# A change to a kernel

A Trainium2 kernel in Tile. Each change is traced through the code before it is run; then its result is given, and at the end why.

## The inputs

From the reference program:

~~~python
kernel_name = 'mk_gps_d1_gnn_r16_424d7e'
~~~

The reference program's inputs, by name, type and shape:

~~~text
x: float32 [3125, 512]
src: int32 [53125]
dst: int32 [53125]
L0_gnn_w_self: float32 [512, 512]
L0_gnn_w_neigh: float32 [512, 512]
L0_gnn_bias: float32 [512]
L0_gnn_gamma: float32 [512]
L0_gnn_beta: float32 [512]
L0_mix_Wq: float32 [512, 512]
L0_mix_Wk: float32 [512, 512]
L0_mix_Wv: float32 [512, 512]
L0_mix_Wo: float32 [512, 512]
L0_mix_omega_q: float32 [64, 64]
L0_mix_omega_k: float32 [64, 64]
L0_ffn_gate_w: float32 [512, 8]
L0_ffn_gate_b: float32 [8]
L0_ffn_w1: float32 [8, 512, 1024]
L0_ffn_b1: float32 [8, 1024]
L0_ffn_w2: float32 [8, 1024, 512]
L0_ffn_b2: float32 [8, 512]
~~~

## The kernel

This version passes the check below. Parts that the changes do not touch are left out, as marked.

~~~python
from contextlib import ExitStack, nullcontext
import concourse.bass as bass
import concourse.tile as tile
from concourse import mybir
from concourse._compat import with_exitstack
from concourse.masks import make_identity
F32 = mybir.dt.float32
F32R = mybir.dt.float32r
F16 = mybir.dt.float16
I32 = mybir.dt.int32
AF = mybir.ActivationFunctionType
OP = mybir.AluOpType
AX = mybir.AxisListType
ET = mybir.EngineType
P = 128
N = 3125
D = 512
NT = 25
# ... lines 19 to 27 stand in the diff
CH = 416
NEP = CH * P
BN = 32
NBK = -(-N // BN)
CB = 5
WIN = CB * P
TABR = NP + P
E, F = 8, 1024
FC = F // P
SL = 256
MAXB = -(-N // SL)
CAP = MAXB * SL
CT = CAP // P
NB = (2 * N + E * (SL - 1)) // SL
ND = NB - E
# ... lines 43 to 47 left out
@with_exitstack
def gps_layer(ctx, tc, x, ed, dstr, first, sorts, src_c, dst_c, wsT, wnT, bias, gamma, beta, wq, wk, wv, wo,
              om_q, om_k, gate_w, gate_b, w1, b1, w2, b2, out):
    nc = tc.nc
    PSUM = bass.MemoryType.PSUM
    consts = ctx.enter_context(tc.tile_pool(name="consts", bufs=1))
# ... lines 54 to 61 stand in the diff
    def rows(ap, t, n=1):
        return ap[t * P:(t + n) * P, :].rearrange("(t p) d -> p t d", p=P)
    def iota(shape, name, pattern, base=0, mult=0, dt=F32, pool=consts):
        t = pool.tile(shape, dt, name=name)
        nc.gpsimd.iota(t, pattern=pattern, base=base, channel_multiplier=mult,
                       allow_small_or_imprecise_dtypes=True)
        return t
    def low(dst, s, hi):
        nc.vector.tensor_sub(dst, s, hi.bitcast(F32))
    def mm3(o, a, b, first=True, last=True):
        (ah, al), (bh, bl) = a, b
        nc.tensor.matmul(o, ah, bh, start=first, stop=False)
        nc.tensor.matmul(o, ah, bl, start=False, stop=False)
        nc.tensor.matmul(o, al, bh, start=False, stop=last)
    ident = consts.tile([P, P], F32, name="ident")
    make_identity(nc, ident)
    eps = consts.tile([P, 1], F32, name="eps")
    nc.vector.memset(eps, LN_EPS)
    ones = consts.tile([P, P], F32, name="ones")
    nc.vector.memset(ones, 1.0)
    one16 = consts.tile([P, 2], F16, name="one16")
    nc.vector.memset(one16, 1.0)
    iot = iota([P, 2 * P], "iot", [[1, 2 * P]])
    diff = iota([P, P], "diff", [[1, P]], mult=-1)
    pair = {}
    for nm, om in (("q", om_q), ("k", om_k)):
        pair[nm] = consts.tile([P, P], F32, name="pair_" + nm)
# ... lines 89 to 98 stand in the diff
    for i in range(4):
        va = consts.tile([P, H, HD + 1], F32, name=f"va{i}")
        nc.vector.memset(va[:, :, HD:], 1.0)
        vas.append(va)
    bc = {}
    for name, v, n in (("bias", bias, D), ("gamma", gamma, D), ("beta", beta, D), ("gate_b", gate_b, E)):
        bc[name] = consts.tile([P, n], F32, name="bc_" + name)
        nc.scalar.dma_start(bc[name], v.to_broadcast([P, n]))
    w_g = consts.tile([P, KC, E], F32, name="w_g")
    nc.scalar.dma_start(w_g, gate_w.rearrange("(k p) f -> p k f", p=P))
    win = consts.tile([P, NBK, CB, 2], I32, name="win")
    lg = consts.tile([P, NT, E], F32, name="lg")
    table = consts.tile([P, E * CT], F32, name="table")
    run = consts.tile([P, E], F32, name="run")
    nc.vector.memset(run, 0.0)
    table_i = consts.tile([P, E * CT], I32, name="table_i")
    plan = consts.tile([P, ND, 2], I32, name="plan")
# ... lines 116 to 127 stand in the diff
        nc.scalar.activation(rs[:, :n], mv[:, :n, 1], AF.Sqrt, bias=eps)
        nc.vector.reciprocal(rs[:, :n], rs[:, :n])
        nc.vector.scalar_tensor_tensor(of[:, :n], mv[:, :n, 0], -1.0, rs[:, :n], op0=OP.mult, op1=OP.mult)
        return rs, of
    def normed(dst, s, st, i=0):
        rs, of = st
# ... lines 134 to 152 stand in the diff
        return hi, lo
    bad_i = small.tile([1, 2], I32, name="bad_i", bufs=1)
    lo_i = small.tile([NBK, 1], I32, name="lo_i", bufs=1)
    with tc.tile_pool(name="find", bufs=1) as xp:
        def wide(name, dt=F32):
            return stream.tile([P, D], dt, name=name, tag="s")
        heads = wide("heads", I32)[:NBK, :CH]
        nc.scalar.dma_start(heads, first.to_broadcast([NBK, CH]))
        headf = wide("headf")[:NBK, :CH]
        nc.vector.tensor_copy(headf, heads)
        ds = wide("ds", I32)[:, :CH + 1]
        nc.scalar.dma_start(ds, sorts)
        df = wide("df")[:, :CH + 1]
        nc.vector.tensor_copy(df, ds)
# ... lines 167 to 169 left out
        nc.vector.scalar_tensor_tensor(junk, df[:, 1:], 0.0, df[:, :CH], op0=OP.add, op1=OP.is_lt, accum_out=bad)
        starts = []
        for u in range(2):
            edge = iota([NBK, 1], f"edge{u}", [[0, 1]], base=u * BN, mult=BN, pool=xp)
            ch = xp.tile([NBK, 1], F32, name=f"ch{u}")
            nc.vector.tensor_scalar(junk[:NBK], headf, edge, None, op0=OP.is_lt, op1=OP.add, accum_out=ch)
            nc.vector.tensor_scalar(ch, ch, -1.0, 0.0, op0=OP.add, op1=OP.max)
            ci = xp.tile([NBK, 1], I32, name=f"ci{u}")
            nc.vector.tensor_copy(ci, ch)
            pt, pf = [v[:NBK, u * P:(u + 1) * P] for v in (part, partf)]
            nc.gpsimd.indirect_dma_start(out=pt, out_offset=None, in_=dstr[:, :],
                                         in_offset=bass.IndirectOffsetOnAxis(ap=ci[:, 0:1], axis=0))
            nc.vector.tensor_copy(pf, pt)
            inn = xp.tile([NBK, 1], F32, name=f"inn{u}")
            nc.vector.tensor_scalar(junk[:NBK, :P], pf, edge, None, op0=OP.is_lt, op1=OP.add, accum_out=inn)
            st = xp.tile([NBK, 1], F32, name=f"st{u}")
            nc.vector.scalar_tensor_tensor(st, ch, float(P), inn, op0=OP.mult, op1=OP.add)
            starts.append(st)
        full = xp.tile([NBK, 1], F32, name="full")
        nc.vector.tensor_sub(full, starts[1], starts[0])
        nc.vector.tensor_scalar(full, full, float(WIN), None, op0=OP.is_gt)
        nc.vector.tensor_add(bad[:NBK], bad[:NBK], full)
        pb = mm("pb")
        nc.tensor.matmul(pb[:, :2], ones, bad.to_broadcast([P, 2]), start=True, stop=True)
        nc.vector.tensor_copy(bad_i, pb[:1, :2])
        means = iota([NBK, 1], "means", [[0, 1]], base=NEP + WIN, mult=WIN, pool=xp)
        nc.vector.tensor_sub(means, means, starts[0])
        nc.vector.scalar_tensor_tensor(means, pb[:NBK, :1], 0.0, means, op0=OP.is_gt, op1=OP.mult)
        nc.vector.tensor_add(lo_i, means, starts[0])
# ... lines 199 to 222 stand in the diff
            zero = stream.tile([P, D], F32, name="zero", tag="s")
            nc.vector.memset(zero, 0.0)
            for r in range(0, TABR, P):
                nc.sync.dma_start(tab[r:r + P, :], zero)
            before = ep.tile([P, P], F32, name="before")
            nc.vector.tensor_scalar(before, diff, 0.0, None, op0=OP.is_lt)
            spare = iota([P, 1], "spare", [[0, 1]], base=NP, mult=1, pool=ep)
            count = mm("count")
            for c in range(CH):
# ... lines 232 to 236 left out
                nc.sync.dma_start(drow, dstr[c:c + 1, :].to_broadcast([P, P]))
                dc = ep.tile([P, 1], F32, name="dc")
                nc.vector.tensor_copy(dc, dst)
                same = ep.tile([P, P], F16, name="same")
                nc.vector.tensor_scalar(same, drow, dc, None, op0=OP.is_equal)
                junk = ep.tile([P, P], F32, name="junk")
                seen = ep.tile([P, 1], F32, name="seen")
                nc.vector.scalar_tensor_tensor(junk, drow, dc, before, op0=OP.is_equal, op1=OP.mult,
# ... lines 245 to 247 left out
                nc.vector.scalar_tensor_tensor(to, seen, 0.0, to, op0=OP.is_gt, op1=OP.mult)
# ... lines 249 to 256 left out
                nc.vector.tensor_scalar(hi_f, hi_f, 1.0 / P, None, op0=OP.mult)
                oh_l = ep.tile([P, P], F16, name="oh_l")
                nc.vector.tensor_scalar(oh_l, iot[:, :P], lo_f, None, op0=OP.is_equal)
                oh_h = ep.tile([P, NT], F16, name="oh_h")
                nc.vector.tensor_scalar(oh_h, iot[:, :NT], hi_f, None, op0=OP.is_equal)
                got = stream.tile([P, 2 * D], F16, name="got", tag="s")
                nc.gpsimd.indirect_dma_start(
                    out=got, out_offset=None, in_=xh_d[:, :],
                    in_offset=bass.IndirectOffsetOnAxis(ap=src[:, 0:1], axis=0))
                pr = mm("pr")
                nc.tensor.matmul(pr, same, got[:, :D], start=True, stop=False)
                nc.tensor.matmul(pr, same, got[:, D:], start=False, stop=True)
                nc.tensor.matmul(count[:, :NT], oh_l, oh_h, start=(c == 0), stop=(c == CH - 1))
                sums = stream.tile([P, D], F32, name="sums", tag="s")
                nc.scalar.copy(sums, pr)
                nc.gpsimd.indirect_dma_start(
                    out=tab[:, :], out_offset=bass.IndirectOffsetOnAxis(ap=row[:, 0:1], axis=0),
                    in_=sums, in_offset=None, compute_op=OP.add)
            rc = ep.tile([P, NT], F32, name="rcs")
            nc.vector.tensor_scalar(rc, count[:, :NT], 1.0, None, op0=OP.max)
            nc.vector.reciprocal(rc, rc)
            for t in range(NT):
                av = stream.tile([P, D], F32, name="avg", tag="s")
                nc.sync.dma_start(av, tab[t * P:(t + 1) * P, :])
                nc.vector.tensor_scalar(av, av, rc[:, t:t + 1], None, op0=OP.mult)
                rb = stream.tile([P, 2 * D], F16, name="rb2", tag="s")
# ... lines 283 to 508 stand in the diff
    lower = iota([P, E, E], "lower", [[-1, E], [1, E]], pool=routep)
    nc.vector.tensor_scalar(lower, lower, 0.0, None, op0=OP.is_lt)
    after = routep.tile([P, P], F32, name="after")
    nc.vector.tensor_scalar(after, diff, 0.0, None, op0=OP.is_gt)
    tokf = iota([P, NT], "tokf", [[P, NT]], mult=1, pool=routep)
    real = routep.tile([P, NT], F32, name="real")
    nc.vector.tensor_scalar(real, tokf, float(N), None, op0=OP.is_lt)
    tok1 = routep.tile([P, NT], F32, name="tok1")
    nc.vector.scalar_tensor_tensor(tok1, tokf, 1.0, real, op0=OP.add, op1=OP.mult)
    ebase = iota([P, E], "ebase", [[CAP, E]], pool=routep)
    routed = []
    def route(t0, n):
        rp = routep
        ts = slice(t0, t0 + n)
        def tl(shape, name, dt=F32):
            return rp.tile([P, RB * shape], dt, name=name, bufs=1)[:, :n * shape]
# ... lines 525 to 530 left out
        nc.vector.tensor_tensor(gt4, L[:, :, None, :].to_broadcast(shape4), L[:, :, :, None].to_broadcast(shape4), op=OP.is_gt)
        nc.vector.tensor_tensor(eq4, L[:, :, None, :].to_broadcast(shape4), L[:, :, :, None].to_broadcast(shape4), op=OP.is_equal)
        nc.vector.tensor_mul(eq4, eq4, lower[:, None, :, :].to_broadcast(shape4))
        nc.vector.tensor_add(gt, gt, eq)
        rank = v3(tl(E, "rank"))
        nc.vector.tensor_reduce(rank, gt4, AX.X, OP.add)
        realb = real[:, ts, None].to_broadcast([P, n, E])
        tmp = v3(tl(E, "rtmp"))
# ... lines 539 to 571 left out
        nc.vector.tensor_scalar(key, pos, float(SL), float(E), op0=OP.is_ge, op1=OP.mult)
# ... lines 573 to 580 left out
        rec = rp.tile([P, RB, 8], F32, name="rec", bufs=2)
        nc.vector.memset(rec[:, :n, :], 0.0)
        nc.vector.tensor_copy(rec[:, :n, TOK], tokf[:, ts])
        slot = [tl(1, "slot0"), tl(1, "slot1")]
        for i, (fg, fe) in enumerate(((GLO, ELO), (GHI, EHI))):
            for o, s in ((rec[:, :n, fg], ge), (rec[:, :n, fe], iot[:, None, :E].to_broadcast([P, n, E])), (slot[i], pos)):
                nc.vector.tensor_mul(tmp, lh[i], s)
                nc.vector.tensor_reduce(o, tmp, AX.X, OP.add)
        nc.vector.scalar_tensor_tensor(rec[:, :n, PLO], rec[:, :n, ELO], -float(CAP), slot[0], op0=OP.mult, op1=OP.add)
        nc.sync.dma_start(rows(xr_d, t0, n)[:, :, D:], rec[:, :n, :])
        pT = mm("pT")
        for i in range(2):
# ... lines 593 to 598 left out
            nc.vector.tensor_scalar(col, col, 1.0 / P, None, op0=OP.mult)
            for j in range(n):
                ohl = rp.tile([P, P], F32R, name="ohl", bufs=2)
                nc.vector.tensor_scalar(ohl, iot[:, :P], lane[:, j:j + 1], None, op0=OP.is_equal)
                tv = rp.tile([P, 2 * P], F32R, name="tv", bufs=2)
                nc.vector.tensor_scalar(tv, iot, col[:, j:j + 1], tok1[:, t0 + j:t0 + j + 1], op0=OP.is_equal, op1=OP.mult)
                nc.tensor.matmul(pT[:, :2 * P], ohl, tv, start=(i == 0 and j == 0), stop=(i == 1 and j == n - 1))
        if routed:
            nc.vector.tensor_add(table, table, pT[:, :E * CT])
        else:
# ... lines 609 to 631 stand in the diff
    nc.vector.tensor_tensor(need, run[:, :, None].to_broadcast([P, E, MAXB - 1]), need, op=OP.is_gt)
    nx = routep.tile([P, E], F32, name="nx")
    nc.vector.tensor_reduce(nx, need, AX.X, OP.add)
    ends = routep.tile([P, E], F32, name="ends")
    nc.vector.tensor_copy(ends[:, 0:1], nx[:, 0:1])
# ... lines 637 to 639 left out
    nc.gpsimd.iota(past, pattern=[[1, ND], [0, E - 1]], base=0, channel_multiplier=0,
                   allow_small_or_imprecise_dtypes=True)
    shape = [P, ND, E - 1]
    nc.vector.tensor_tensor(past, past, ends[:, None, :E - 1].to_broadcast(shape), op=OP.is_ge)
    nc.gpsimd.iota(eid[:, :E], pattern=[[1, E]], base=0, channel_multiplier=0,
                   allow_small_or_imprecise_dtypes=True)
    nc.vector.tensor_reduce(eid[:, E:], past, AX.X, OP.add)
    nc.vector.tensor_mul(past, past, nx[:, None, :E - 1].to_broadcast(shape))
    ej = routep.tile([P, ND], F32, name="ej")
    nc.vector.tensor_reduce(ej, past, AX.X, OP.add)
    nc.vector.tensor_sub(ej, iota([P, ND], "nth", [[1, ND]], base=1, pool=routep), ej)
# ... lines 651 to 653 left out
    nc.vector.tensor_scalar(pl3[:, :, 1], eid[:, E:], float(CT), None, op0=OP.mult)
    nc.vector.scalar_tensor_tensor(pl3[:, :, 1], ej, float(SL // P), pl3[:, :, 1], op0=OP.mult, op1=OP.add)
    nc.vector.memset(later[:, 0:1], float((E - 1) * SL))
    nc.vector.tensor_scalar(later[:, 1:], ends[:, :E - 1], float(SL), float((E - 1) * SL), op0=OP.mult, op1=OP.add)
# ... lines 658 to 661 left out
    main.close()
    with tc.tile_pool(name="ffn", bufs=2) as fp, tc.tile_pool(name="ps4", bufs=2, space=PSUM) as ps:
        pace = []
        def block(b):
            if b < E:
                we, c1_s, c2_s = slice(b, b + 1), slice(b, b + 1), slice(b, b + 1)
                tk = table_i[:, b * CT:b * CT + 2]
            else:
# ... lines 670 to 672 left out
                we = bass.ds(e, 1)
                tk = fp.tile([P, 2], I32, name="tk")
                nc.sync.dma_start(tk, t_d[:, bass.ds(tcol, 2)])
            tf = fp.tile([P, 2], F32, name="tf")
            nc.vector.tensor_copy(tf, tk)
            ti = fp.tile([P, 2], I32, name="ti")
            nc.vector.tensor_scalar(ti, tf, -1.0, 0.0, op0=OP.add, op1=OP.max)
            xb = fp.tile([P, 2, XW], F32, name="xb")
            for s in range(2):
                nc.gpsimd.indirect_dma_start(out=xb[:, s, :], out_offset=None, in_=xr_d[:, :],
# ... lines 683 to 689 stand in the diff
                hi = fp.tile([P, 1024], F32R, name="wt_hi", bufs=10)
                lo = fp.tile([P, 1024], F32R, name="wt_lo", bufs=10)
                a = src.shape[1]
                load = nc.sync.dma_start(raw.rearrange("p (a b) -> p a b", a=a), src)
                nc.scalar.copy(hi, raw)
                low(lo, raw, hi)
                pace.append(load)
                return [u.rearrange("p (a b) -> p a b", a=a) for u in (hi, lo)]
            a1 = [piece(w1[we].rearrange("o (k p) f -> p (o k) f", p=P)[:, :, i * 256:(i + 1) * 256])
                  for i in range(FC // 2)]
            xh = fp.tile([P, KC, SL], F32R, name="xh")
            xl = fp.tile([P, KC, SL], F32R, name="xl")
            for k in range(0, KC, 2):
                pt = ps.tile([P, 2, SL], F32, name="pte")
                for u in range(2):
                    for s in range(2):
                        nc.tensor.transpose(pt[:, u, s * P:(s + 1) * P], xb[:, s, (k + u) * P:(k + u + 1) * P], ident)
                nc.scalar.copy(xh[:, k:k + 2, :], pt)
                low(xl[:, k:k + 2, :], pt, xh[:, k:k + 2, :])
            rc = xb[:, :, D:]
            v = fp.tile([P, 8, 2], F32, name="v")
            me = eid[:, b:b + 1]
            nc.vector.tensor_scalar(v[:, 0, :], rc[:, :, ELO], me, None, op0=OP.is_equal)
            nc.vector.tensor_scalar(v[:, 1, :], rc[:, :, EHI], me, None, op0=OP.is_equal)
            at = fp.tile([P, 2, E], F32, name="at")
            nc.vector.tensor_tensor(at, iot[:, None, :E].to_broadcast([P, 2, E]),
# ... lines 716 to 732 left out
            z = fp.tile([P, 2, D], F32, name="z")
            for s in range(2):
                nc.gpsimd.indirect_dma_start(out=z[:, s, :], out_offset=None, in_=z_d[:NP + b * SL, :],
                                             in_offset=bass.IndirectOffsetOnAxis(ap=zi[:, s:s + 1], axis=0))
            hh = fp.tile([P, FC, SL], F32R, name="hh")
            hl = fp.tile([P, FC, SL], F32R, name="hl")
            for f in range(0, FC, 2):
                ph = ps.tile([P, 2, SL], F32, name="phe")
                h = fp.tile([P, 2, SL], F32, name="he")
                wh, wl = a1[f // 2]
                for u in range(2):
                    for k in range(KC):
                        sl = slice(u * P, (u + 1) * P)
                        mm3(ph[:, u, :], (wh[:, k, sl], wl[:, k, sl]), (xh[:, k, :], xl[:, k, :]), k == 0, k == KC - 1)
                    nc.scalar.activation(h[:, u, :], ph[:, u, :], AF.Relu, bias=c1[:, f + u:f + u + 1])
                nc.scalar.copy(hh[:, f:f + 2, :], h)
                low(hl[:, f:f + 2, :], h, hh[:, f:f + 2, :])
            py = [ps.tile([P, D], F32, name=f"pye{s}") for s in range(2)]
            for i in range(FC // 2):
                wh, wl = piece(w2[we].rearrange("o (k p) f -> p (o k) f", p=P)[:, 2 * i:2 * i + 2, :])
                for u in range(2):
                    f = 2 * i + u
                    for s in range(2):
                        sl = slice(s * P, (s + 1) * P)
                        mm3(py[s], (hh[:, f, sl], hl[:, f, sl]), (wh[:, u, :], wl[:, u, :]), f == 0, f == FC - 1)
            y = fp.tile([P, 2, D], F32, name="y")
# ... lines 759 to 765 stand in the diff
        for b in range(E + SURE):
            block(b)
        left = nc.values_load(more[0:1, 0:1], min_val=0, max_val=ND)
        for b0 in range(E + SURE, NB, 2):
            with tc.If(left > b0 - E):
# ... lines 771 to 776 stand in the diff
    from concourse.bass_utils import run_bass_kernel_spmd
    def given(name):
        return np.asarray(inputs[name])
    x = np.zeros((NP, D), np.float32)
    x[:N] = given("x")
    ed = np.zeros((NEP + WIN + NBK * WIN, 2), np.int32)
    ed[:, 1] = NP - 1
    own = ed[NEP + WIN:].reshape(NBK, WIN, 2)[:, :BN]
    own[:, :, 1] = np.arange(NBK * BN).reshape(NBK, BN)
# ... lines 786 to 790 left out
    arrays = {
# ... lines 792 to 794 left out
        "first": dst[:, 0][None],
# ... lines 796 to 798 left out
        "wsT": given(pre + "gnn_w_self").T,
        "wnT": given(pre + "gnn_w_neigh").T,
        "bias": given(pre + "gnn_bias")[None],
# ... lines 802 to 818 left out
    args = [nc.dram_tensor(n, a.shape, mybir.dt.from_np(a.dtype), kind="ExternalInput").ap()
# ... lines 820 to 824 left out
~~~

## The check

Each version is built for the chip and then run in the instruction-level simulator with its race detector on. The run must end, and the outputs must be finite and agree with the reference within bounds. A version can fail by a data race, a semaphore race, a deadlock, NaN or inf, wrong values, a read of memory that it has not written, or a refusal by the build. The simulator fills memory that was never written with NaN and refuses most reads of bytes that still belong to an earlier tile. Tile gives a tile its slot at its first write; tiles of one tag take their slots in the order in which the code first writes them, while other ready work may be reordered; a deadlock over slots is found when the kernel is built. The race detector takes semaphore waits and drains, with what follows from them, as order. Queue order serves between TensorE's matmuls and transposes, except in the row-tile case below; on another engine it does not order a compute instruction's write after an earlier compute instruction's read, whatever the distance. It also counts as data races, when nothing orders them, two engines on one PSUM bank and 32-partition quadrant, reads included; two matmuls from different row tiles of one tiling mode into one bank and quadrant; and two Pool instructions in which different Q7 cores both read or both write the same 16 partitions, the cores being counted from each operand's start partition. A wait on an engine's compute instruction covers its earlier compute instructions. Most reads of SBUF or PSUM bytes last written under another tensor's name are refused, padding included.

## Change 1, to the kernel above

~~~diff
--- before.py
+++ after.py
@@ -19,9 +19,8 @@
 NP = NT * P
 LAST = N - (NT - 1) * P
 KC = D // P
-SIZES = [3] * 7 + [2] * 2
-GROUPS = [(sum(SIZES[:g]), n) for g, n in enumerate(SIZES)]
-GT = max(SIZES)
+GT = 4
+GROUPS = [(g, min(GT, NT - g)) for g in range(0, NT, GT)]
 H, HD = 8, 64
 W = 2 * (HD + 1)
 NE = 53125
@@ -54,8 +53,6 @@
     dram = ctx.enter_context(tc.tile_pool(name="dram", bufs=1, space=bass.MemoryType.DRAM))
     xh_d = dram.tile([NP, 2 * D], F16, name="xh_d")
     tab = dram.tile([TABR, D], F32, name="tab")
-    ag_d = dram.tile([NP, D], F32, name="ag_d")
-    hs_d = dram.tile([NP, D], F32, name="hs_d")
     xr_d = dram.tile([NP, XW], F32, name="xr_d")
     z_d = dram.tile([NP + NB * SL, D], F32, name="z_d")
     t_d = dram.tile([P, E * CT], I32, name="t_d")
@@ -89,10 +86,6 @@
         nc.vector.memset(pair[nm], 0.0)
         for s in range(2):
             nc.sync.dma_start(pair[nm][s * HD:(s + 1) * HD, s * HD:(s + 1) * HD], om)
-    head2 = consts.tile([P, 2], F32, name="head2")
-    nc.vector.memset(head2, 0.0)
-    for s in range(2):
-        nc.vector.memset(head2[s * HD:(s + 1) * HD, s:s + 1], 1.0)
     kv = consts.tile([P, H // 2, W], F32, name="kv")
     nc.vector.memset(kv, 0.0)
     vas = []
@@ -116,12 +109,11 @@
     eid = consts.tile([P, NB], F32, name="eid")
     later = consts.tile([P, E], F32, name="later")
     more = consts.tile([P, 2], I32, name="more")
-    def norm_stats(pool, srcs, tag):
+    def norm_stats(pool, srcs, tag, keep=None):
         n = len(srcs)
         st = pool.tile([P, GT, 6], F32, name="st" + tag, bufs=2)
         mv = pool.tile([P, GT, 2], F32, name="mv" + tag, bufs=2)
-        rs = pool.tile([P, GT], F32, name="rs" + tag, bufs=2)
-        of = pool.tile([P, GT], F32, name="of" + tag, bufs=2)
+        rs, of = keep or [pool.tile([P, GT], F32, name=nm + tag, bufs=2) for nm in ("rs", "of")]
         for i, s in enumerate(srcs):
             nc.vector.bn_stats(st[:, i, :], s)
             nc.vector.bn_aggr(mv[:, i, :], st[:, i, :])
@@ -134,19 +126,17 @@
         nc.scalar.activation(dst, s, AF.Identity, scale=rs[:, i:i + 1], bias=of[:, i:i + 1])
     main = ExitStack()
     ps = main.enter_context(tc.tile_pool(name="ps", bufs=1, space=PSUM))
-    big = main.enter_context(tc.tile_pool(name="big", bufs=len(GROUPS) + 1))
-    stream = main.enter_context(tc.tile_pool(name="stream", bufs=9))
+    wp = main.enter_context(tc.tile_pool(name="wp", bufs=4))
+    stream = main.enter_context(tc.tile_pool(name="stream", bufs=NS))
     small = main.enter_context(tc.tile_pool(name="small", bufs=2))
+    gp = main.enter_context(tc.tile_pool(name="gnn", bufs=2))
     def mm(name="mm"):
         return ps.tile([P, D], F32, name=name, tag="mm", bufs=5)
-    phase1 = ExitStack()
-    wp = phase1.enter_context(tc.tile_pool(name="wp", bufs=4))
-    fp = phase1.enter_context(tc.tile_pool(name="feat", bufs=2))
-    def weight(pool, ap):
-        hi = pool.tile([P, KC, D], F32R, name="w_hi", tag="hi")
-        lo = pool.tile([P, KC, D], F32R, name="w_lo", tag="lo")
+    def weight(ap):
+        hi = wp.tile([P, KC, D], F32R, name="w_hi", tag="hi")
+        lo = wp.tile([P, KC, D], F32R, name="w_lo", tag="lo")
         for k in range(KC):
-            raw = pool.tile([P, D], F32, name="w_raw", tag="raw", bufs=2)
+            raw = wp.tile([P, D], F32, name="w_raw", tag="raw", bufs=2)
             nc.sync.dma_start(raw, ap[k * P:(k + 1) * P, :])
             nc.scalar.copy(hi[:, k, :], raw)
             low(lo[:, k, :], raw, hi[:, k, :])
@@ -199,24 +189,28 @@
     def window(b):
         o = nc.values_load(lo_i[b:b + 1, 0:1], engines=[ET.SP], min_val=0, max_val=NEP + NBK * WIN)
         nc.sync.dma_start(win[:, b], ed[bass.ds(o, WIN), :].rearrange("(p c) t -> p c t", c=CB))
-    xn = {}
+    xns = {}
     ws = {}
+    rs0 = consts.tile([P, NT], F32, name="rs0")
+    of0 = consts.tile([P, NT], F32, name="of0")
     for g, (t0, n) in enumerate(GROUPS):
         xt = []
         for i in range(n):
             xt.append(stream.tile([P, D], F32, name="xt", tag="s"))
             nc.sync.dma_start(xt[i], x[(t0 + i) * P:(t0 + i + 1) * P, :])
-        st = norm_stats(small, xt, "0")
-        xn[g] = big.tile([P, GT, D], F32, name="xn", tag="big")
+        st = norm_stats(small, xt, "0", (rs0[:, t0:t0 + n], of0[:, t0:t0 + n]))
         for i in range(n):
             t = t0 + i
-            normed(xn[g][:, i, :], xt[i], st, i)
+            xn = gp.tile([P, D], F32, name="xn", bufs=3) if t < EARLY else gp.tile([P, D], F32, name="h")
+            normed(xn, xt[i], st, i)
+            if t < EARLY:
+                xns[t] = xn
             rb = stream.tile([P, 2 * D], F16, name="rb", tag="s")
-            nc.scalar.copy(rb[:, :D], xn[g][:, i, :])
-            nc.vector.tensor_sub(rb[:, D:], xn[g][:, i, :], rb[:, :D])
+            nc.scalar.copy(rb[:, :D], xn)
+            nc.vector.tensor_sub(rb[:, D:], xn, rb[:, :D])
             nc.scalar.dma_start(xh_d[t * P:(t + 1) * P, :], rb)
-        if g < 4:
-            ws["vkqs"[g]] = weight(wp, (wv, wk, wq, wsT)[g])
+        if g < 2:
+            ws["vk"[g]] = weight((wv, wk)[g])
     cnt = ps.tile([P, NT], F32, name="cnt")
     def any_edges():
         with tc.tile_pool(name="edge", bufs=1) as ep:
@@ -283,226 +277,225 @@
                 nc.scalar.copy(rb[:, :D], av)
                 nc.vector.tensor_sub(rb[:, D:], av, rb[:, :D])
                 nc.sync.dma_start(xh_d[t * P:(t + 1) * P, :], rb)
-    phi = {}
-    def group1(g):
-        t0, n = GROUPS[g]
-        w = n * P
-        hi, lo = [], []
+    blk = iota([P, NBK], "blk", [[BN, NBK]])
+    aggs = {}
+    def edge_steps():
+        for t in range(NT):
+            nb = min(4, NBK - 4 * t)
+            r = nb * BN
+            bs = slice(4 * t, 4 * t + nb)
+            dl = small.tile([P, CB, 4], F32, name="dl")
+            nc.vector.tensor_copy(dl[:, :, :nb], win[:, bs, :, 1].rearrange("p b c -> p c b"))
+            nc.vector.tensor_sub(dl[:, :, :nb], dl[:, :, :nb], blk[:, None, bs].to_broadcast([P, CB, nb]))
+            oh = small.tile([P, CB, 4, BN], F16, name="oh")
+            shape = [P, CB, nb, BN]
+            nc.vector.tensor_tensor(oh[:, :, :nb, :], iot[:, None, None, :BN].to_broadcast(shape),
+                                    dl[:, :, :nb, None].to_broadcast(shape), op=OP.is_equal)
+            pa = ps.tile([P, D], F32, name="pagg", bufs=2)
+            for c in range(CB):
+                got = []
+                for j in range(nb):
+                    got.append(stream.tile([P, 2 * D], F16, name="got", tag="s"))
+                    nc.gpsimd.indirect_dma_start(
+                        out=got[j], out_offset=None, in_=xh_d[:, :],
+                        in_offset=bass.IndirectOffsetOnAxis(ap=win[:, 4 * t + j, c, 0:1], axis=0))
+                for half in range(2):
+                    for j in range(nb):
+                        nc.tensor.matmul(pa[j * BN:(j + 1) * BN, :], oh[:, c, j, :],
+                                         got[j][:, half * D:(half + 1) * D],
+                                         start=(c == 0 and half == 0), stop=(c == CB - 1 and half == 1),
+                                         skip_group_check=True)
+                if c == CB - 1:
+                    for u in range(CB):
+                        nc.tensor.matmul(cnt[:r, t:t + 1], oh[:, u, :nb, :].rearrange("p b n -> p (b n)"), one16[:, :1],
+                                         start=(u == 0), stop=(u == CB - 1))
+                    rc = small.tile([P, 1], F32, name="rc")
+                    nc.vector.tensor_scalar(rc[:r], cnt[:r, t:t + 1], 1.0, None, op0=OP.max)
+                    nc.vector.reciprocal(rc[:r], rc[:r])
+                    av = aggs[t] = gp.tile([P, D], F32, name="av", bufs=AGG)
+                    if r < P:
+                        nc.vector.memset(av, 0.0)
+                    nc.scalar.activation(av[:r], pa[:r], AF.Copy, scale=rc[:r])
+                yield t
+    steps = edge_steps()
+    clock = [0.0, 0.0, -1]
+    def spend(us):
+        clock[0] += us
+        while clock[1] and clock[0] >= clock[1]:
+            clock[0] -= clock[1]
+            clock[2] = next(steps, NT)
+    def turned(s, name, scale=None):
+        pt = mm("pt_" + name)
         for k in range(KC):
-            pt = mm("pt")
-            for i in range(n):
-                nc.tensor.transpose(pt[:, i * P:(i + 1) * P], xn[g][:, i, k * P:(k + 1) * P], ident)
-            hi.append(fp.tile([P, GT * P], F32R, name="xT_hi", bufs=KC))
-            lo.append(fp.tile([P, GT * P], F32R, name="xT_lo", bufs=KC))
-            nc.scalar.copy(hi[k][:, :w], pt[:, :w])
-            low(lo[k][:, :w], pt[:, :w], hi[k][:, :w])
-        del xn[g]
-        phi[g] = big.tile([P, GT, D], F32, name="phi", tag="big")
-        vts, fks = {}, {}
-        def V(i):
-            pv = mm("pv")
-            sl = slice(i * P, (i + 1) * P)
-            for k in range(KC):
-                mm3(pv, (hi[k][:, sl], lo[k][:, sl]), [u[:, k, :] for u in ws["v"]], k == 0, k == KC - 1)
-            nc.scalar.copy(vas[(t0 + i) % len(vas)][:, :, :HD], pv.rearrange("p (h d) -> p h d", h=H))
-        def S(i):
-            pv = mm("phs")
-            sl = slice(i * P, (i + 1) * P)
-            for k in range(KC):
-                mm3(pv, (hi[k][:, sl], lo[k][:, sl]), [u[:, k, :] for u in ws["s"]], k == 0, k == KC - 1)
-            hs = fp.tile([P, D], F32, name="hs", bufs=1)
-            nc.vector.tensor_add(hs, pv, bc["bias"])
-            nc.sync.dma_start(hs_d[(t0 + i) * P:(t0 + i + 1) * P, :], hs)
-        def proj(what, m):
-            pv = mm("p" + what)[:, :w]
+            nc.tensor.transpose(pt[:, k * P:(k + 1) * P], s[:, k * P:(k + 1) * P], ident)
+        spend(0.44)
+        if name in ("q", "r"):
+            o = gp.tile([P, D], F32, name="turn", bufs=3)
+            nc.scalar.copy(o, pt)
+            return o
+        hi = gp.tile([P, D], F32R, name=name + "_hi", bufs=HB[name])
+        lo = gp.tile([P, D], F32R, name=name + "_lo", bufs=HB[name])
+        nc.scalar.copy(hi, pt)
+        low(lo, pt, hi)
+        return hi, lo
+    def times(o, s, w, first=True, last=True):
+        for k in range(KC):
+            sl = slice(k * P, (k + 1) * P)
+            mm3(o, (s[0][:, sl], s[1][:, sl]), (w[0][:, k, :], w[1][:, k, :]), first and k == 0, last and k == KC - 1)
+            spend(0.648)
+    xTs, nat, tur, fea = {}, {}, {}, {}
+    def node(t, load):
+        if t in xns:
+            xn = xns.pop(t)
+        else:
+            xt = load(t)
+            xn = gp.tile([P, D], F32, name="xn", bufs=3)
+            normed(xn, xt, (rs0, of0), t)
+        xTs[t] = turned(xn, "x")
+    def loaded(t):
+        xt = gp.tile([P, D], F32, name="x_t")
+        nc.sync.dma_start(xt, x[t * P:(t + 1) * P, :])
+        return xt
+    def values(t):
+        pv = mm("pv")
+        times(pv, xTs[t], ws["v"])
+        nc.scalar.copy(vas[t % len(vas)][:, :, :HD], pv.rearrange("p (h d) -> p h d", h=H))
+    def vectors(t, what):
+        pv = mm("p" + what)
+        times(pv, xTs[t], ws[what])
+        v = gp.tile([P, D], F32, name="vec")
+        sq = gp.tile([P, D], F32, name="sq")
+        nc.scalar.mul(v, pv, HD ** -0.5)
+        nc.scalar.activation(sq, v, AF.Square)
+        nk = gp.tile([P, H], F32, name="nk", bufs=3)
+        nc.vector.tensor_reduce(nk, sq.rearrange("p (h d) -> p h d", h=H), AX.X, OP.add)
+        nc.vector.tensor_scalar(nk, nk, 1e-16, -0.5, op0=OP.max, op1=OP.mult)
+        nc.scalar.activation(nk, nk, AF.Exp)
+        nc.vector.tensor_scalar(nk, nk, 1e-8, None, op0=OP.max)
+        nat[t, what] = v, nk
+    def turn_vectors(t, what):
+        v, nk = nat.pop((t, what))
+        tur[t, what] = turned(v, "q"), nk
+    def features(t, what):
+        vT, nk = tur.pop((t, what))
+        pf = mm("pf")
+        for m in range(KC):
             sl = slice(m * P, (m + 1) * P)
-            for k in range(KC):
-                mm3(pv, [u[:, k, sl] for u in ws[what]], (hi[k][:, :w], lo[k][:, :w]), k == 0, k == KC - 1)
-            vT = fp.tile([P, GT * P], F32, name="vT")
-            v2 = fp.tile([P, GT * P], F32, name="v2")
-            nc.scalar.mul(vT[:, :w], pv, HD ** -0.5)
-            nc.scalar.activation(v2[:, :w], pv, AF.Square, scale=HD ** -0.5)
-            vts[what, m] = vT, v2
-        def feats(what, m):
-            vT, v2 = vts.pop((what, m))
-            pf = mm("pf")
-            for i in range(n):
-                nc.tensor.matmul(pf[:, i * P:(i + 1) * P], vT[:, i * P:(i + 1) * P], pair[what], start=True, stop=True)
-            for i in range(n):
-                nc.tensor.matmul(pf[:, w + 2 * i:w + 2 * i + 2], v2[:, i * P:(i + 1) * P], head2, start=True, stop=True)
-            nk = fp.tile([P, 2 * GT], F32, name="nk")
-            nc.vector.tensor_scalar(nk[:, :2 * n], pf[:, w:w + 2 * n], 1e-16, -0.5, op0=OP.max, op1=OP.mult)
-            f = fp.tile([P, GT, P], F32, name="f")
-            nc.vector.tensor_scalar(f[:, :n, :], pf[:, :w].rearrange("p (i d) -> p i d", d=P), 50.0, None, op0=OP.min)
-            nc.scalar.activation(nk[:, :2 * n], nk[:, :2 * n], AF.Exp)
-            nc.scalar.activation(f[:, :n, :], f[:, :n, :], AF.Exp)
-            nc.vector.tensor_scalar(nk[:, :2 * n], nk[:, :2 * n], 1e-8, None, op0=OP.max)
-            o = f[:, :n, :] if what == "k" else phi[g][:, :n, m * P:(m + 1) * P]
-            for s in range(2):
-                sl = slice(s * HD, (s + 1) * HD)
-                nc.vector.tensor_mul(o[:, :, sl], f[:, :n, sl],
-                                     nk[:, :2 * n].rearrange("p (i s) -> p i s", s=2)[:, :, s:s + 1].to_broadcast([P, n, HD]))
-            fks[m] = f
-        def sums(m):
-            f = fks.pop(m)
-            pkv = mm("pkv")
-            for i in range(n):
-                t = t0 + i
-                r = P if t < NT - 1 else LAST
-                nc.tensor.matmul(pkv[:, :W], f[:r, i, :], vas[t % len(vas)][:r, 2 * m:2 * m + 2, :],
-                                 start=(i == 0), stop=(i == n - 1))
-            nc.vector.tensor_add(kv[:, m, :], kv[:, m, :], pkv[:, :W])
-        steps = [(V, i) for i in range(n)]
-        steps += [(proj, "k", 0), (proj, "k", 1), (feats, "k", 0), (proj, "k", 2), (feats, "k", 1), (sums, 0),
-                  (proj, "k", 3), (feats, "k", 2), (sums, 1), (proj, "q", 0), (feats, "k", 3), (sums, 2),
-                  (proj, "q", 1), (feats, "q", 0), (sums, 3), (proj, "q", 2), (feats, "q", 1),
-                  (proj, "q", 3), (feats, "q", 2), (S, 0), (feats, "q", 3)] + [(S, i) for i in range(1, n)]
-        for fn, *args in steps:
-            fn(*args)
-    blk = iota([P, NBK], "blk", [[BN, NBK]])
-    def edges(t):
-        nb = min(4, NBK - 4 * t)
-        r = nb * BN
-        bs = slice(4 * t, 4 * t + nb)
-        dl = small.tile([P, 4, CB], F32, name="dl")
-        nc.vector.tensor_copy(dl[:, :nb], win[:, bs, :, 1])
-        nc.vector.tensor_sub(dl[:, :nb], dl[:, :nb], blk[:, bs, None].to_broadcast([P, nb, CB]))
-        oh = small.tile([P, 4 * CB, BN], F16, name="oh")
-        nc.vector.tensor_tensor(oh[:, :nb * CB], iot[:, None, :BN].to_broadcast([P, nb * CB, BN]),
-                                dl[:, :nb].rearrange("p b c -> p (b c)")[:, :, None].to_broadcast([P, nb * CB, BN]),
-                                op=OP.is_equal)
-        pa = ps.tile([P, D], F32, name="pagg", bufs=2)
-        for c in range(CB):
-            got = []
-            for j in range(nb):
-                got.append(stream.tile([P, 2 * D], F16, name="got", tag="s"))
-                nc.gpsimd.indirect_dma_start(
-                    out=got[j], out_offset=None, in_=xh_d[:, :],
-                    in_offset=bass.IndirectOffsetOnAxis(ap=win[:, 4 * t + j, c, 0:1], axis=0))
-            for half in range(2):
-                for j in range(nb):
-                    nc.tensor.matmul(pa[j * BN:(j + 1) * BN, :], oh[:, j * CB + c, :],
-                                     got[j][:, half * D:(half + 1) * D],
-                                     start=(c == 0 and half == 0), stop=(c == CB - 1 and half == 1),
-                                     skip_group_check=True)
-            for j in range(nb):
-                nc.tensor.matmul(cnt[j * BN:(j + 1) * BN, t:t + 1], oh[:, j * CB + c, :], one16[:, :1],
-                                 start=(c == 0), stop=(c == CB - 1), skip_group_check=True)
-        rc = small.tile([P, 1], F32, name="rc")
-        nc.vector.tensor_scalar(rc[:r], cnt[:r, t:t + 1], 1.0, None, op0=OP.max)
-        nc.vector.reciprocal(rc[:r], rc[:r])
-        av = small.tile([P, D], F32, name="av")
-        nc.scalar.activation(av[:r], pa[:r], AF.Copy, scale=rc[:r])
-        nc.scalar.dma_start(ag_d[t * P:t * P + r, :], av[:r])
+            nc.tensor.matmul(pf[:, sl], vT[:, sl], pair[what], start=True, stop=True)
+        spend(0.87)
+        f = gp.tile([P, D], F32, name="f")
+        nc.vector.tensor_scalar(f, pf, 50.0, None, op0=OP.min)
+        nc.scalar.activation(f, f, AF.Exp)
+        fh = f.rearrange("p (h d) -> p h d", h=H)
+        nc.vector.tensor_mul(fh, fh, nk[:, :, None].to_broadcast([P, H, HD]))
+        fea[t] = f
+    def sums(t):
+        f = fea.pop(t)
+        r = P if t < NT - 1 else LAST
+        for a in range(0, H // 2, 2):
+            pkv = mm("pkv")[:, :2 * W].rearrange("p (b d) -> p b d", b=2)
+            for m in range(2):
+                nc.tensor.matmul(pkv[:, m, :], f[:r, (a + m) * P:(a + m + 1) * P],
+                                 vas[t % len(vas)][:r, 2 * (a + m):2 * (a + m) + 2, :], start=True, stop=True)
+            nc.vector.tensor_add(kv[:, a:a + 2, :], kv[:, a:a + 2, :], pkv)
+        spend(0.9)
+    def keys(s):
+        if s < NT:
+            values(s)
+        if 0 <= s - 1 < NT:
+            turn_vectors(s - 1, "k")
+        if s + 1 < NT:
+            node(s + 1, loaded)
+        if s < NT:
+            vectors(s, "k")
+        if 0 <= s - 1 < NT:
+            features(s - 1, "k")
+        if 0 <= s - 2 < NT:
+            sums(s - 2)
+            del xTs[s - 2]
     for b in range(12):
         window(b)
-    group1(0)
+    node(0, loaded)
+    for i in range(EARLY - 1):
+        keys(i)
     hit = nc.values_load(bad_i[0:1, 0:1], min_val=0, max_val=NEP + NBK)
     with tc.If(hit > 0):
         any_edges()
     for b in range(12, NBK):
         window(b)
-    done = 0
-    for g in range(1, len(GROUPS)):
-        for _ in range(2 if g > 1 else 1):
-            edges(done)
-            done += 1
-        group1(g)
-    phase1.close()
-    wp = main.enter_context(tc.tile_pool(name="wp2", bufs=2))
-    gp = main.enter_context(tc.tile_pool(name="gnn", bufs=2))
+    ws["q"], ws["s"] = weight(wq), weight(wsT)
+    clock[1] = PACE[0]
+    for i in range(EARLY - 1, NT + 2):
+        keys(i)
     k1 = gp.tile([P, D], F32, name="k1", bufs=1)
-    w_n = weight(wp, wnT)
-    w_m = wp.tile([P, KC, D], F32R, name="m_hi", tag="hi"), wp.tile([P, KC, D], F32R, name="m_lo", tag="lo")
-    for a in range(H // 2):
-        kvm = gp.tile([P, P], F32, name="kvm")
-        nc.vector.memset(kvm, 0.0)
-        kd = gp.tile([P, P], F32, name="kd")
-        for s in range(2):
-            sl = slice(s * HD, (s + 1) * HD)
-            nc.vector.tensor_copy(kvm[sl, sl], kv[sl, a, s * (HD + 1):s * (HD + 1) + HD])
-            o = s * (HD + 1) + HD
-            nc.vector.tensor_scalar(kd[sl, :], ident[sl, :], kv[sl, a, o:o + 1], None, op0=OP.mult)
-        pk = mm("pk1")
-        nc.tensor.matmul(pk[:, :P], ones, kd, start=True, stop=True)
-        nc.vector.tensor_copy(k1[:, a * P:(a + 1) * P], pk[:, :P])
-        pt = mm("pkt")
-        nc.tensor.transpose(pt[:, :P], kvm, ident)
-        kvt = gp.tile([P, P], F32, name="kvt")
-        nc.scalar.copy(kvt, pt[:, :P])
-        wr = wp.tile([P, D], F32, name="w_raw", tag="raw", bufs=2)
-        nc.sync.dma_start(wr, wo[a * P:(a + 1) * P, :])
-        pm = mm("pm")
-        nc.tensor.matmul(pm, kvt, wr, start=True, stop=True)
-        nc.scalar.copy(w_m[0][:, a, :], pm)
-        low(w_m[1][:, a, :], pm, w_m[0][:, a, :])
-    mixed, fronts = {}, {}
-    def halves(s, name):
-        pt = mm("pt_" + name)
-        for k in range(KC):
-            nc.tensor.transpose(pt[:, k * P:(k + 1) * P], s[:, k * P:(k + 1) * P], ident)
-        hi = gp.tile([P, D], F32R, name=name + "_hi")
-        lo = gp.tile([P, D], F32R, name=name + "_lo")
-        nc.scalar.copy(hi, pt)
-        low(lo, pt, hi)
-        return hi, lo
-    def times(o, s, w):
-        for k in range(KC):
-            sl = slice(k * P, (k + 1) * P)
-            mm3(o, (s[0][:, sl], s[1][:, sl]), (w[0][:, k, :], w[1][:, k, :]), k == 0, k == KC - 1)
-    where = {t0 + i: (g, i) for g, (t0, n) in enumerate(GROUPS) for i in range(n)}
-    def mix0(t):
-        g, i = where[t]
-        f = phi[g][:, i, :]
-        fh = f.rearrange("p (h d) -> p h d", h=H)
-        tmp = gp.tile([P, D], F32, name="tmp", bufs=1)
+    ws["n"] = weight(wnT)
+    ws["m"] = w_m = wp.tile([P, KC, D], F32R, name="m_hi", tag="hi"), wp.tile([P, KC, D], F32R, name="m_lo", tag="lo")
+    def fold():
+        for a in range(H // 2):
+            kvm = small.tile([P, P], F32, name="kvm")
+            nc.vector.memset(kvm, 0.0)
+            kd = small.tile([P, P], F32, name="kd")
+            for s in range(2):
+                sl = slice(s * HD, (s + 1) * HD)
+                nc.vector.tensor_copy(kvm[sl, sl], kv[sl, a, s * (HD + 1):s * (HD + 1) + HD])
+                o = s * (HD + 1) + HD
+                nc.vector.tensor_scalar(kd[sl, :], ident[sl, :], kv[sl, a, o:o + 1], None, op0=OP.mult)
+            pk = mm("pk1")
+            nc.tensor.matmul(pk[:, :P], ones, kd, start=True, stop=True)
+            nc.vector.tensor_copy(k1[:, a * P:(a + 1) * P], pk[:, :P])
+            pt = mm("pkt")
+            nc.tensor.transpose(pt[:, :P], kvm, ident)
+            kvt = small.tile([P, P], F32, name="kvt")
+            nc.scalar.copy(kvt, pt[:, :P])
+            wr = wp.tile([P, D], F32, name="w_raw", tag="raw", bufs=2)
+            nc.sync.dma_start(wr, wo[a * P:(a + 1) * P, :])
+            pm = mm("pm")
+            nc.tensor.matmul(pm, kvt, wr, start=True, stop=True)
+            nc.scalar.copy(w_m[0][:, a, :], pm)
+            low(w_m[1][:, a, :], pm, w_m[0][:, a, :])
+    xts, agT, phT, mixed, xrs = {}, {}, {}, {}, {}
+    def kept(t):
+        xts[t] = loaded(t)
+        return xts[t]
+    def weigh(t):
+        f = fea.pop(t)
+        tmp = gp.tile([P, D], F32, name="sq")
         nc.vector.tensor_mul(tmp, f, k1)
         den = gp.tile([P, H], F32, name="den")
         nc.vector.tensor_reduce(den, tmp.rearrange("p (h d) -> p h d", h=H), AX.X, OP.add)
         nc.vector.reciprocal(den, den)
-        nc.vector.tensor_mul(tmp.rearrange("p (h d) -> p h d", h=H), fh, den[:, :, None].to_broadcast([P, H, HD]))
-        mixed[t] = halves(tmp, "ph")
-    def mix1(t):
-        x_t = gp.tile([P, D], F32, name="x_t")
-        nc.sync.dma_start(x_t, x[t * P:(t + 1) * P, :])
+        fh = f.rearrange("p (h d) -> p h d", h=H)
+        nc.vector.tensor_mul(fh, fh, den[:, :, None].to_broadcast([P, H, HD]))
+        fea[t] = f
+    def mix(t):
         po = mm("po")
-        times(po, mixed.pop(t), w_m)
-        nc.vector.tensor_add(x_t, po, x_t)
-        mixed[t] = x_t
-    def gnn0(t):
-        ag = gp.tile([P, D], F32, name="ag")
-        r = min(P, NBK * BN - t * P)
-        if r < P:
-            nc.vector.memset(ag, 0.0)
-        nc.sync.dma_start(ag[:r], ag_d[t * P:t * P + r, :])
-        fronts[t] = halves(ag, "ag")
-    def gnn1(t):
-        hs = gp.tile([P, D], F32, name="hs2")
-        nc.sync.dma_start(hs, hs_d[t * P:(t + 1) * P, :])
+        times(po, phT.pop(t), ws["m"])
+        xi = xts.pop(t)
+        nc.vector.tensor_add(xi, po, xi)
+        mixed[t] = xi
+    def graph(t):
         ph = mm("ph")
-        times(ph, fronts.pop(t), w_n)
+        times(ph, xTs.pop(t), ws["s"], last=False)
+        times(ph, agT.pop(t), ws["n"], first=False)
         h = gp.tile([P, D], F32, name="h")
-        nc.vector.tensor_add(h, ph, hs)
+        nc.vector.tensor_add(h, ph, bc["bias"])
         normed(h, h, norm_stats(small, [h], "1"))
         nc.vector.tensor_mul(h, h, bc["gamma"])
         nc.vector.tensor_add(h, h, bc["beta"])
-        xi = mixed.pop(t)
+        mixed[t] = h, mixed[t]
+    def total(t):
+        h, xi = mixed.pop(t)
         nc.vector.scalar_tensor_tensor(xi, h, 0.0, xi, op0=OP.max, op1=OP.add)
         nc.sync.dma_start(z_d[t * P:(t + 1) * P, :], xi)
-        xr = gp.tile([P, D], F32, name="xr")
+        xr = xrs[t] = gp.tile([P, D], F32, name="xr")
         normed(xr, xi, norm_stats(small, [xi], "2"))
         nc.sync.dma_start(xr_d[t * P:(t + 1) * P, :D], xr)
-        fronts[t] = xr
-    def gnn2(t):
-        xr = fronts.pop(t)
-        pt = mm("pt_r")
-        for k in range(KC):
-            nc.tensor.transpose(pt[:, k * P:(k + 1) * P], xr[:, k * P:(k + 1) * P], ident)
-        rT = gp.tile([P, D], F32, name="rT", bufs=1)
-        nc.scalar.copy(rT, pt)
+    def logits(t):
+        rT = turned(xrs.pop(t), "r")
         pl = mm("pl")
         for k in range(KC):
             nc.tensor.matmul(pl[:, :E], rT[:, k * P:(k + 1) * P], w_g[:, k, :], start=(k == 0), stop=(k == KC - 1))
+        spend(0.85)
         nc.vector.tensor_add(lg[:, t, :], pl[:, :E], bc["gate_b"])
     RB = 6
     routep = main.enter_context(tc.tile_pool(name="route", bufs=1))
@@ -609,23 +602,33 @@
             nc.vector.tensor_copy(table, pT[:, :E * CT])
         routed.append(t0)
     batches = {5: (0, 6), 11: (6, 6), 17: (12, 6), 22: (18, 5), 24: (23, 2)}
-    for t in range(NT + 2):
-        if t < NT:
-            if done <= t:
-                edges(done)
-                done += 1
-            if done < NT and t % 2 == 0:
-                edges(done)
-                done += 1
-            mix0(t)
-            gnn0(t)
-        if 1 <= t <= NT:
-            mix1(t - 1)
-            gnn1(t - 1)
-        if t >= 2:
-            gnn2(t - 2)
-            if t - 2 in batches:
-                route(*batches[t - 2])
+    clock[1] = PACE[1]
+    node(0, kept)
+    for s in range(NT + 3):
+        if s < NT:
+            vectors(s, "q")
+        if s == 0:
+            fold()
+        if 0 <= s - 1 < NT:
+            phT[s - 1] = turned(fea.pop(s - 1), "p")
+            while clock[2] < s - 1:
+                clock[2] = next(steps, NT)
+            agT[s - 1] = turned(aggs.pop(s - 1), "a")
+        if s < NT:
+            turn_vectors(s, "q")
+        if s + 1 < NT:
+            node(s + 1, kept)
+        if 0 <= s - 2 < NT:
+            logits(s - 2)
+            if s - 2 in batches:
+                route(*batches[s - 2])
+        if s < NT:
+            features(s, "q")
+            weigh(s)
+        if 0 <= s - 1 < NT:
+            mix(s - 1)
+            graph(s - 1)
+            total(s - 1)
     need = routep.tile([P, E, MAXB - 1], F32, name="need")
     nc.gpsimd.iota(need, pattern=[[0, E], [SL, MAXB - 1]], base=SL, channel_multiplier=0,
                    allow_small_or_imprecise_dtypes=True)
@@ -683,7 +686,7 @@
                                              in_offset=bass.IndirectOffsetOnAxis(ap=ti[:, s:s + 1], axis=0))
             c1 = fp.tile([P, FC], F32, name="c1")
             nc.sync.dma_start(c1, b1[we].rearrange("o p k -> p (o k)"))
-            c2 = fp.tile([P, D], F32, name="c2", bufs=1)
+            c2 = fp.tile([P, D], F32, name="c2")
             nc.sync.dma_start(c2, b2[we, :].to_broadcast([P, D]))
             def piece(src):
                 raw = fp.tile([P, 1024], F32, name="raw", bufs=4)
@@ -759,7 +762,7 @@
             for s in range(2):
                 nc.vector.tensor_add(y[:, s, :], py[s], c2)
                 nc.vector.scalar_tensor_tensor(y[:, s, :], y[:, s, :], v[:, 2, s:s + 1], z[:, s, :], op0=OP.mult, op1=OP.add)
-            nc.sync.dma_start(z_d[NP + b * SL:NP + (b + 1) * SL, :].rearrange("(s p) d -> p s d", p=P), y)
+            nc.gpsimd.dma_start(z_d[NP + b * SL:NP + (b + 1) * SL, :].rearrange("(s p) d -> p s d", p=P), y)
             for s in range(2):
                 nc.gpsimd.indirect_dma_start(out=out[:, :], out_offset=bass.IndirectOffsetOnAxis(ap=oi[:, s:s + 1], axis=0),
                                              in_=y[:, s, :], in_offset=None, bounds_check=N - 1, oob_is_err=False)
@@ -771,6 +774,11 @@
                 pace.clear()
                 for b in range(b0, min(b0 + 2, NB)):
                     block(b)
+NS = 9
+EARLY = 3
+AGG = 7
+HB = {"x": 3, "a": 1, "p": 1}
+PACE = [3.3, 4.5]
 def kernel(**inputs):
     import numpy as np
     import concourse.bacc as bacc
~~~

### Trace

1. The hunks in order.
   - `GT = 4`, groups of 4 with a last group of 1. `ag_d`, `hs_d` and `head2` go.
   - `norm_stats` gains `keep`. `rs0` and `of0` hold the statistics for all 25 tiles.
   - Pools: `big`, `feat`, `wp2` go. `wp` (bufs 4), `stream` (9), `small` (2) and `gnn` (2) now live together.
   - The first loop keeps `xn` only for t < 3. Others use tag `h`. Only wv and wk load there.
   - `group1` and `edges` become `edge_steps`, `keys`, `vectors`, `features` and `sums`, with `spend` advancing the edge generator.
   - Phase 2 becomes `fold`, `mix`, `graph`, `total`, `logits`, in a new step loop.
   - FFN: `c2` gets two buffers, and the y store moves to the gpsimd queue.
   - Constants: NS 9, EARLY 3, AGG 7, HB, PACE.

2. PSUM: tag `mm` has 5 banks, `pagg` 2 and `cnt` 1, which is 8. The FFN pool has four names at 2, also 8. It fits.

3. SBUF during main, per partition.
   - consts about 27.8 KB; wp 4·8192·2 + 4096 = 69632; stream 18432; small about 7000.
   - gnn: xn 6144, h 4096, av 14336, turn 6144, x_hi/x_lo 12288, a 4096, p 4096, x_t 4096, vec 4096, sq 4096, nk 96, f 4096, k1 2048, den 64, xr 4096 = 73888.
   - These come to about 196.8 KB of about 212,800 bytes, leaving roughly 16 KB. The route tiles likely take about 12 KB, but part of `route` is left out, so the total is not exact. No overflow is shown.
   - FFN: `c2` adds 2048. Visible tiles give about 180.7 KB plus consts 27.8 KB, about 208.5 KB. Lines 716-732 are left out. This too fits on what is printed.

4. Counting matmul: t = 0 gives r = 128. At t = 24, nb = min(4, 98-96) = 2 and r = 64. `oh[:, u, :nb, :]` flattens to 64 contiguous columns. `start=(u == 0)` clears bits over the bank and not data, as the Trainium skill's PSUM page says, so finished columns survive, and u = 1..4 accumulate in column t. For r < P, `nc.vector.memset(av, 0.0)` fills the other rows. This closes.

5. `pkv`: two `start=True, stop=True` matmuls go into columns 0-129 and 130-259 of one bank. The second clears bits only, and nothing accumulates afterwards. At t = 24, r = 53 for both operands. Closed.

6. Does `aggs.pop(s - 1)` ever run before its tile exists? `yield t` stands inside `for c`, so there are 125 yields, and `clock[2]` equals t already after c = 0. Keys spend per node is 0.44 + 2.592 + 2.592 + 0.44 + 0.87 + 0.9 = 7.834, times 25 is 195.9; over 3.3 that is 59 yields, so tiles 0..10 are done at the start of phase 2. A phase 2 step spends about 14.3, or 3.2 yields. Step s needs 5s yields: s = 10 needs 50 and has about 88; s = 25 needs 125, and the generator is exhausted by then. No KeyError.

7. Eleven `av` tiles against AGG = 7: does this lock? `av` 7 waits for the reader of `av` 0, `turned(aggs.pop(0), "a")` at s = 1. That reader needs earlier `mm` tiles. None of them, nor `fold`, needs `av` 7 or a later `pagg` or tag `s` tile. Other ready work may pass, so this one makes no cycle by itself.

8. Other tags in the keys phase. `x_hi` (3): `node(3)` at s = 2 takes the slot of tile 0, last read in `vectors(0, "k")` at s = 0. `f` (2): `features(s-1)` with f(s-2) live makes two. `vec` (2): `turn_vectors(s-1)` comes before `vectors(s)`. `vas` has 4 with s and s-2 in use. `x_t` (2): each is read by `normed` at once and released. `wp`: n and m take the slots of v and k after the last keys step. All close.

9. Tag `x_t` in phase 2. `kept` does `xts[t] = loaded(t)`, and `loaded` makes `gp.tile([P, D], F32, name="x_t")` with the pool's bufs = 2. Here the tile lives on: `mix` does `xi = xts.pop(t)` and `nc.vector.tensor_add(xi, po, xi)`, and `total` reads `xi` for the statistics, for `normed` and for the store to `z_d`. How many are live when the next is written?
   - Before the loop, `node(0, kept)`: x_t 0 takes one slot.
   - s = 0: `node(1, kept)`: x_t 1 takes the other. No `mix`, since s - 1 = -1.
   - s = 1: `vectors(1, "q")`, turned p and a for tile 0, `turn_vectors(1)`, then `node(2, kept)`: x_t 2 wants a third slot. `mix(0)`, `graph(0)` and `total(0)` stand at the end of the same step.

   Three tiles are live against two buffers.

10. Can reordering run `mix(0)` and `total(0)` ahead of the load of x_t 2? `node(2)` does `normed(xn, xt, ...)` and then `turned(xn, "x")`, whose first line is `pt = mm("pt_x")`, tag `mm`. `mix(0)` opens with `po = mm("po")`, the same tag and later in the code. Tiles of one tag are first written in code order, so the first write of `po` for tile 0 follows the first transpose into `pt_x` for tile 2. Five `mm` slots do not help, because it is the order that binds.

11. Are tile 2's values perhaps taken from `xns`? `if t in xns` uses `xns.pop(t)`, and phase 1's `node(0)`, `node(1)`, `node(2)` popped all three entries. Phase 2 takes the `load(t)` branch each time. The chain is then:
   - x_t 2's DMA waits for x_t 0's release;
   - that waits for `total(0)`, which reads the `xi` that `mix(0)` writes;
   - `mix(0)` needs `po`, which must follow `pt_x` of tile 2;
   - `pt_x` of tile 2 needs `xn` of tile 2, which needs x_t 2.

   x_t 1 gives no way out, as it is released only in `total(1)` at s = 2. This is a closed cycle on every schedule.

12. Remaining places. `xTs` in phase 2 has s-1, s, s+1 live with three buffers, which is enough. In the FFN the y store and the scatter both only read `y`; `z_d` readers come through tracked dependencies. Nothing there comes earlier.

13. Weighing: the space totals are close but fit as far as printed, and the `av` lead resolves through reordering. The two-buffer `x_t` with a three-tile life, tied to the in-order `mm` tag, cannot resolve. The forecast is that the build's scheduler will report a deadlock over slots at phase 2 step s = 1.

Verdict before the run: it deadlocks (chance of passing: 5 in 100).

### Result

The version deadlocked.

~~~text
DeadlockException: Deadlock detected!
Tile rec_27779 (needed by I-27780, InstMemset from kernel.py::575) is waiting for a slot of tag 'rec' (without tag= or offset=, a tile's tag is its name) of pool 'route' (bufs=2); all of that tag's slots are held by rec_24565, rec_26167.
Tile x_t_23045 (needed by I-23046, InstDMACopy from kernel.py::357) is waiting for a slot of tag 'x_t' (without tag= or offset=, a tile's tag is its name) of pool 'gnn' (bufs=2); all of that tag's slots are held by x_t_22784, x_t_22940.
Tile av_21927 (needed by I-21928, InstActivation from kernel.py::318) is waiting for a slot of tag 'av' (without tag= or offset=, a tile's tag is its name) of pool 'gnn' (bufs=7); all of that tag's slots are held by av_19908, av_20193, av_20478, av_20774, av_21068, av_21357, av_21642.
Tile rc_22513 (needed by I-22514, InstTensorScalarPtr from kernel.py::313) is waiting for a slot of tag 'rc' (without tag= or offset=, a tile's tag is its name) of pool 'small' (bufs=2); all of that tag's slots are held by rc_21924, rc_22223.
Tile pagg_22264 (needed by I-22281, InstMatmult from kernel.py::304) is waiting for a slot of tag 'pagg' (without tag= or offset=, a tile's tag is its name) of pool 'ps' (bufs=2); all of that tag's slots are held by pagg_21683, pagg_21968.
Tile oh_23007 (needed by I-23008, InstTensorTensor from kernel.py::292) is waiting for a slot of tag 'oh' (without tag= or offset=, a tile's tag is its name) of pool 'small' (bufs=2); all of that tag's slots are held by oh_22262, oh_22556.
Tile dl_23770 (needed by I-23771, InstTensorCopy from kernel.py::288) is waiting for a slot of tag 'dl' (without tag= or offset=, a tile's tag is its name) of pool 'small' (bufs=2); all of that tag's slots are held by dl_23004, dl_23367.
[cut]
~~~

## Trying a fix

Steps 9 to 11 found this cycle. x_t_23045 is tile 2's load; its slots are held by x_t_22784 and x_t_22940, tiles 0 and 1. The `av`, `rc`, `pagg`, `oh`, `dl` and `rec` lines queue behind it. The message is cut. A third `x_t` buffer is needed.

~~~diff
--- before.py
+++ after.py
@@ -354,5 +354,5 @@
         xTs[t] = turned(xn, "x")
     def loaded(t):
-        xt = gp.tile([P, D], F32, name="x_t")
+        xt = gp.tile([P, D], F32, name="x_t", bufs=3)
         nc.sync.dma_start(xt, x[t * P:(t + 1) * P, :])
         return xt
~~~

With three buffers, x_t 2 loads beside tiles 0 and 1, and x_t 3 at s = 2 takes the slot that `total(0)` released in the step before, so three suffice to the end. `av` 7 then gets its slot from `turned(aggs.pop(0), "a")`. The cost is 2048 bytes per partition, against roughly 4 KB left after the likely route tiles. Left-out route lines, or a race hidden so far, are the remaining risks. Chance of passing: 82 in 100.

The patched version passed the check.

The run confirms that a third `x_t` buffer is enough, with `AGG` still 7 and everything else in the change kept; the patched version was not run on a chip. The patch cures the fault and gives up only 2048 bytes per partition. The forecast's "`av` 7 then gets its slot" is false: tile 7 already had one, and `av_21927` is tile 8, waiting for `turned(aggs.pop(1), "a")`. Its "roughly 4 KB left" guessed at left-out lines.

## Why change 1 failed

The deciding rule is given by the check: tiles of one tag are first written in code order, so spare `mm` buffers cannot let a later tile's first write pass an earlier one.

In the kernel before, `mix1` loaded `x_t` and added `po` to it at once, and `gnn1` of the same iteration finished it. No later node's load stood between a load and its last use, so two buffers were enough.

On a chip. The build stops while the instructions are being ordered, so no program exists and nothing reaches a chip.

The trace in hindsight. Steps 9 to 11 hold and decided it. Recounted, 7.834 per node times 25 is 195.85, over 3.3 gives 59 yields; the gnn sum is 73888 bytes; a full second-phase step spends 14.288.

Step 7's "this one makes no cycle by itself" is borne out: the patched version passed with seven `av` buffers. The space totals of step 3 rested partly on left-out lines of `route` and the FFN; the patched version fits with 2048 bytes more. Its pass also agrees with steps 4 and 5 on the counting matmul and `pkv`.

To carry over. When a tile's load is moved ahead of the previous item's last use, count the live tiles at the new load against `bufs`. Then check whether the consumer that frees the old slot must first write a tag that the new item's work writes earlier in code order.
